# A change to a kernel

A Trainium2 kernel in raw Bass. Each change is traced through the code before it is run; then its result is given, and at the end why.

## The inputs

From the reference program:

~~~python
kernel_name = 'mk_hybrid_d1_jaxref_r8_6b6789'
~~~

The reference program's inputs, by name, type and shape:

~~~text
L0_attn_a_x: float32 [1, 2048, 128]
L0_attn_a_x_r: float32 [1, 1, 128]
L0_attn_a_x_w: float32 [1, 1, 128]
L0_attn_a_x_k: float32 [1, 1, 128]
L0_attn_a_x_v: float32 [1, 1, 128]
L0_attn_a_x_a: float32 [1, 1, 128]
L0_attn_a_x_g: float32 [1, 1, 128]
L0_attn_a_w0: float32 [1, 1, 128]
L0_attn_a_w1: float32 [128, 64]
L0_attn_a_w2: float32 [64, 128]
L0_attn_a_a0: float32 [1, 1, 128]
L0_attn_a_a1: float32 [128, 64]
L0_attn_a_a2: float32 [64, 128]
L0_attn_a_v0: float32 [1, 1, 128]
L0_attn_a_v1: float32 [128, 32]
L0_attn_a_v2: float32 [32, 128]
L0_attn_a_g1: float32 [128, 128]
L0_attn_a_g2: float32 [128, 128]
L0_attn_a_k_k: float32 [1, 1, 128]
L0_attn_a_k_a: float32 [1, 1, 128]
L0_attn_a_r_k: float32 [2, 64]
L0_attn_a_Wr: float32 [128, 128]
L0_attn_a_Wk: float32 [128, 128]
L0_attn_a_Wv: float32 [128, 128]
L0_attn_a_Wo: float32 [128, 128]
L0_attn_a_ln_w: float32 [128]
L0_attn_a_ln_b: float32 [128]
L0_attn_b_W_dq: float32 [64, 128]
L0_attn_b_W_uq: float32 [128, 64]
L0_attn_b_W_dkv: float32 [64, 128]
L0_attn_b_W_uk: float32 [128, 64]
L0_attn_b_W_uv: float32 [128, 64]
L0_attn_b_W_o: float32 [128, 128]
L0_ffn_ln1_g: float32 [128]
L0_ffn_ln1_b: float32 [128]
L0_ffn_ln2_g: float32 [128]
L0_ffn_ln2_b: float32 [128]
L0_ffn_Wq: float32 [128, 128]
L0_ffn_Wk: float32 [128, 128]
L0_ffn_Wv: float32 [128, 128]
L0_ffn_Wo: float32 [128, 128]
L0_ffn_Wg: float32 [128, 8]
L0_ffn_W1: float32 [8, 128, 512]
L0_ffn_b1: float32 [8, 512]
L0_ffn_W2: float32 [8, 512, 128]
L0_ffn_b2: float32 [8, 128]
~~~

## The kernel

This version passes the check below. Parts that the changes do not touch are left out, as marked.

~~~python
import concourse.bass as bass
import numpy as np
from concourse import mybir
from contextlib import ExitStack
F32 = mybir.dt.float32
BF16 = mybir.dt.bfloat16
ALU = mybir.AluOpType
ACT = mybir.ActivationFunctionType
AX = mybir.AxisListType
T, C = 2048, 128
P = 128
NT = T // P
NH, DH = 16, 8
BANK = 512
NB = T // BANK
PARTS = 3
ROWS = PARTS * PARTS * DH
MROW = 96
KROWS = MROW + PARTS
VW = 32
SLOTS = 3
MSLOTS = 3
# ... lines 23 to 28 stand in the diff
    USED.append(handle)
    return handle
def clear_semaphores(nc):
    with nc.Block() as block:
        @block.gpsimd
        def _(pool):
            for handle in USED:
                pool.sem_clear(handle)
    USED.clear()
def attention(nc, name, xT, wq, wk, wv, consts, out_yT, causal):
    SCALE = float(DH) ** -0.5
    ident_bf, mask_kq, mask_qk = consts["ident_bf"], consts["mask_kq_bf"], consts["mask_qk_bf"]
    zero_rows = consts["zero_rows"]
    qscr = nc.dram_tensor(name + "_qparts", (PARTS, P + DH, T), BF16, kind="Internal").ap()
    kscr = nc.dram_tensor(name + "_kparts", (PARTS, P + DH, T), BF16, kind="Internal").ap()
# ... lines 44 to 63 stand in the diff
                for n, (w, b) in enumerate(QK):
                    if n >= 4:
                        pe.wait_ge(split, n - 3)
                    nc.tensor.matmul(ps[n % 4][:, :], (wq, wk)[w][:, :], xT[:, b * BANK:(b + 1) * BANK],
                                     start=True, stop=True).then_inc(projected, 1)
                for b in range(NB):
                    n = len(QK) + b
                    pe.wait_ge(split, n - 3)
                    for j in range(4):
                        t = 4 * b + j
                        last = nc.tensor.matmul(ps[n % 4][:, j * P:(j + 1) * P], xT[:, t * P:(t + 1) * P], wv[:, :],
                                                start=True, stop=True)
                    last.then_inc(projected, 1)
            @block.scalar
            def _(act):
                for n, (w, b) in enumerate(QK):
                    cols = slice(b * BANK, (b + 1) * BANK)
                    act.wait_ge(projected, n + 1)
# ... lines 82 to 87 stand in the diff
                    nc.scalar.activation(
# ... lines 89 to 97 stand in the diff
                    cols = slice(b * BANK, (b + 1) * BANK)
                    dve.wait_ge(first, 2 * n + 1)
                    nc.vector.tensor_tensor(rest[:, n % 2, :], ps[n % 4][:, :], parts[:, w, 0, cols],
                                            ALU.subtract).then_inc(second, 1)
                    dve.wait_ge(first, 2 * n + 2)
                    nc.vector.tensor_tensor(parts[:, w, 2, cols], rest[:, n % 2, :], parts[:, w, 1, cols],
                                            ALU.subtract).then_inc(split, 1)
            @block.sync
# ... lines 106 to 165 stand in the diff
                def load(h, s):
                    for a in range(PARTS):
                        rows = slice(a * PARTS * DH, (a + 1) * PARTS * DH)
                        sp.dma_start(qa[rows, s, :], qscr[a, bass.ds(h * DH, DH), :].unsqueeze(1)
                                     .broadcast_to([DH, PARTS, T])).then_inc(loaded[s], 16)
                        sp.dma_start(ka[rows, s, :], kscr[:, bass.ds(h * DH, DH), :]
                                     .rearrange("b d t -> d b t")).then_inc(loaded[s], 16)
# ... lines 173 to 188 stand in the diff
                def head(h, u, first=False, last=False):
                    if not last:
                        if not first:
# ... lines 192 to 211 stand in the diff
                    if kt == 0 and half == 0:
                        pe.wait_ge(top_in, (h + 1) * PARTS * 16)
                    if half in halves(kt):
                        n = h * NHALF + AHEAD[kt] + halves(kt).index(half)
                        slot = SLOT_OF[kt, half]
                        pe.wait_ge(expd, n + 1)
                        for q0, q1 in blocks(kt, half):
                            diag = causal and q0 == kt * P
                            o = q0 - half * 1024
                            last = nc.tensor.matmul(sps[slot][:, o:o + q1 - q0], ka[0:KROWS, s, kt * P:(kt + 1) * P],
                                                    qa[0:KROWS, s, q0:q1], start=True, stop=not diag)
                            if diag:
                                last = nc.tensor.matmul(sps[slot][:, o:o + P], mask_kq[:, :], ident_bf[:, :],
                                                        start=False, stop=True)
                        last.then_inc(scored, 1)
                def weigh(h, s, kt):
                    pe.wait_ge(expd, 2 + h * NHALF + AHEAD[kt + 1])
# ... lines 229 to 235 stand in the diff
                        last = nc.tensor.matmul(ops[VW * g:VW * (g + 1), q0 - g * BANK:BANK],
                                                vh[:, s, kt * VW:(kt + 1) * VW], prob[:, kt % PSLOTS, q0:q1],
# ... lines 238 to 315 stand in the diff
                    nc.vector.tensor_tensor(top[:, 1, :], top[:, 0, :], topp[:, 0, :], ALU.subtract).then_inc(chain, 1)
                    dve.wait_ge(chain, h * 4 + 3)
                    nc.vector.tensor_copy(topp[:, 1, :], top[:, 1, :]).then_inc(chain, 1)
# ... lines 319 to 362 stand in the diff
def normalize(nc, name, src, dst, dstT, consts, gain=None, bias=None, dst_off=0):
    with ExitStack() as ctx:
        sb = lambda n, s, d: ctx.enter_context(nc.sbuf_tensor(name + n, s, d))
        sem = lambda n: semaphore(nc, ctx, name + n)
        stats = sb("stats", [P, NT, 6], F32)
        mv = sb("mv", [P, NT, 2], F32)
        veps = sb("veps", [P, NT], F32)
        dev = sb("dev", [P, NT], F32)
        inv = sb("inv", [P, NT], F32)
        ps = [ctx.enter_context(nc.psum_tensor(f"{name}ps{i}", [P, BANK], F32)) for i in range(4)]
        stat, root, normed, turned, moved = (sem(x) for x in ("stat", "root", "normed", "turned", "moved"))
        with nc.Block() as block:
            @block.vector
            def _(dve):
                for t in range(NT):
                    nc.vector.bn_stats(stats[:, t, :], src[:, t, :]).then_inc(stat, 1)
                dve.wait_ge(stat, NT)
                for t in range(NT):
                    nc.vector.bn_aggr(mv[:, t, :], stats[:, t, :]).then_inc(stat, 1)
                dve.wait_ge(stat, 2 * NT)
                nc.vector.tensor_scalar(veps[:, :], mv[:, :, 1], EPS_LN, None, ALU.add).then_inc(stat, 1)
                dve.wait_ge(root, 1)
                nc.vector.reciprocal(inv[:, :], dev[:, :]).then_inc(stat, 1)
                dve.wait_ge(stat, 2 * NT + 2)
                for t in range(NT):
                    nc.vector.tensor_scalar(dst[:, t, :], src[:, t, :], mv[:, t, 0:1], inv[:, t:t + 1],
                                            ALU.subtract, ALU.mult).then_inc(normed, 1)
                dve.wait_ge(normed, NT)
            @block.scalar
            def _(act):
                act.wait_ge(stat, 2 * NT + 1)
                nc.scalar.activation(dev[:, :], veps[:, :], ACT.Sqrt).then_inc(root, 1)
                if dstT is not None:
                    for b in range(NB):
                        act.wait_ge(turned, b + 1)
                        out = dstT[:, dst_off + b * BANK:dst_off + (b + 1) * BANK]
                        if gain is None:
                            nc.scalar.activation(out, ps[b][:, :], ACT.Copy).then_inc(moved, 1)
# ... lines 401 to 406 left out
                def _(pe):
                    for t in range(NT):
                        pe.wait_ge(normed, t + 1)
                        last = nc.tensor.transpose(ps[t // 4][:, (t % 4) * P:(t % 4 + 1) * P], dst[:, t, :],
                                                   consts["ident"])
                        if t % 4 == 3:
                            last.then_inc(turned, 1)
def project_add(nc, name, srcT, w, addend, dst, consts, also=None):
    with ExitStack() as ctx:
        sem = lambda n: semaphore(nc, ctx, name + n)
        ps = [ctx.enter_context(nc.psum_tensor(f"{name}ps{i}", [P, BANK], F32)) for i in range(4)]
        made, added = sem("made"), sem("added")
        with nc.Block() as block:
            @block.tensor
            def _(pe):
                for t in range(NT):
                    out = ps[t // 4][:, (t % 4) * P:(t % 4 + 1) * P]
                    if w is None:
                        last = nc.tensor.transpose(out, srcT[:, t * P:(t + 1) * P], consts["ident"])
                    else:
                        last = nc.tensor.matmul(out, srcT[:, t * P:(t + 1) * P], w[:, :], start=True, stop=True)
                    if t % 4 == 3:
                        last.then_inc(made, 1)
            @block.vector
            def _(dve):
                for b in range(NB):
                    dve.wait_ge(made, b + 1)
                    nc.vector.tensor_tensor(dst[:, 4 * b:4 * b + 4, :], ps[b][:, :].rearrange("p (t c) -> p t c", t=4),
                                            addend[:, 4 * b:4 * b + 4, :], ALU.add).then_inc(added, 1)
                dve.wait_ge(added, NB)
                if also is not None:
                    nc.vector.tensor_tensor(dst[:, :, :], dst[:, :, :], also[:, :, :], ALU.add).then_inc(added, 1)
                    dve.wait_ge(added, NB + 1)
def experts(nc, name, mT, wg, w1_d, b1T, w2_d, b2T, accT, consts):
    wscr = nc.dram_tensor(name + "_weights", (E_N, T), F32, kind="Internal").ap()
    loop = ExitStack()
    gelu = semaphore(nc, loop, name + "gelu")
    down = semaphore(nc, loop, name + "down")
    scaled = semaphore(nc, loop, name + "scaled")
    with ExitStack() as ctx:
        sb = lambda n, s, d: ctx.enter_context(nc.sbuf_tensor(name + n, s, d))
        sem = lambda n: semaphore(nc, ctx, name + n)
# ... lines 449 to 462 left out
        lps = ctx.enter_context(nc.psum_tensor(name + "lps", [P, NT, E_N], F32))
        wps = ctx.enter_context(nc.psum_tensor(name + "wps", [P, P], F32))
# ... lines 465 to 467 left out
        with nc.Block() as block:
            @block.tensor
            def _(pe):
                for t in range(NT):
                    last = nc.tensor.matmul(lps[:, t, :], mT[:, t * P:(t + 1) * P], wg[:, :], start=True, stop=True)
                last.then_inc(logits, 1)
                pe.wait_ge(ready, 1)
                nc.tensor.transpose(wps[:, :], wts[:, :, :].rearrange("p t e -> p (t e)"), consts["ident"])\
                    .then_inc(wt, 1)
            @block.scalar
            def _(act):
                act.wait_ge(step, 2)
                nc.scalar.activation(ex[:, :, :], lg[:, :, :], ACT.Exp).then_inc(expd, 1)
            @block.vector
            def _(dve):
# ... lines 483 to 485 left out
                nc.vector.reduce_max(mx[:, :], lps[:, :, :], AX.X).then_inc(step, 1)
# ... lines 487 to 489 left out
                nc.vector.reduce_sum(sm[:, :], ex[:, :, :], AX.X).then_inc(step, 1)
                dve.wait_ge(step, 3)
                nc.vector.reciprocal(rc[:, :], sm[:, :]).then_inc(step, 1)
                dve.wait_ge(step, 4)
                nc.vector.tensor_tensor(prob[:, :, :], ex[:, :, :], wide(rc[:, :]), ALU.mult).then_inc(step, 1)
# ... lines 495 to 503 left out
                nc.vector.reciprocal(r2[:, :], s2[:, :]).then_inc(step, 1)
# ... lines 505 to 509 left out
                for j in range(TOP):
                    nc.vector.tensor_tensor(pick[:, j, :, :], pick[:, j, :, :], wide(big[:, :, j]),
                                            ALU.mult).then_inc(step, 1)
# ... lines 513 to 515 left out
                nc.vector.tensor_tensor(wts[:, :, :], lg[:, :, :], wide(r2[:, :]), ALU.mult).then_inc(ready, 1)
# ... lines 517 to 519 left out
            def _(sp):
                for s in (gelu, down, scaled):
                    sp.sem_inc(s, 1)
                sp.wait_ge(wt_sb, 1)
                for t in range(NT):
                    sp.dma_start(wscr[:, t * P:(t + 1) * P], wT[t * E_N:(t + 1) * E_N, :]).then_inc(kept, 16)
                sp.wait_ge(kept, NT * 16)
    with loop as ctx:
        sb = lambda n, s, d: ctx.enter_context(nc.sbuf_tensor(name + n, s, d))
        sem = lambda n: semaphore(nc, ctx, name + n)
        w1 = sb("w1", [P, 2, F_N], F32)
        w2 = sb("w2", [P, 2, FC, C], F32)
        wb = sb("wb", [P, 2, T], F32)
        hid = sb("hid", [P, 2, FC, BANK], F32)
        part = sb("part", [P, 2, BANK], F32)
        b1p = sb("b1p", [P, 2 * FC], F32)
        hps = [ctx.enter_context(nc.psum_tensor(f"{name}h{i}", [P, BANK], F32)) for i in range(FC)]
        yps = [ctx.enter_context(nc.psum_tensor(f"{name}y{i}", [P, BANK], F32)) for i in range(2)]
        loaded = [sem("loaded0"), sem("loaded1")]
        up = sem("up")
        summed = sem("summed")
        with nc.Block() as block:
            @block.sync
            def _(sp):
                def load(e, u):
                    sp.dma_start(w1[:, u, :], w1_d[bass.ds(e, 1), :, :].rearrange("o c f -> (o c) f")).then_inc(loaded[u], 16)
                    sp.dma_start(w2[:, u, :, :], w2_d[bass.ds(e, 1), :, :].rearrange("o (k p) c -> (o p) k c", p=P)).then_inc(loaded[u], 16)
                    sp.dma_start(b1p[:, u * FC:(u + 1) * FC], b1T[:, bass.ds(e * FC, FC)]).then_inc(loaded[u], 16)
                    sp.dma_start(wb[:, u, :], wscr[bass.ds(e, 1), :].broadcast_to([P, T])).then_inc(loaded[u], 16)
                load(0, 0)
                load(1, 1)
                with sp.Fori(0, E_N // 2 - 1) as i:
# ... lines 552 to 555 left out
            def _(pe):
                def raise_(i, k):
                    u, b = divmod(k, NB)
                    if b == 0:
                        pe.wait_ge(loaded[u], (i + 1) * 64)
# ... lines 561 to 576 left out
                with pe.Fori(0, E_N // 2) as i:
# ... lines 578 to 584 left out
            def _(act):
                with act.Fori(0, E_N // 2) as i:
                    for k in range(2 * NB):
                        if k % NB == 0:
                            act.wait_ge(loaded[k // NB], (i + 1) * 64)
# ... lines 590 to 599 left out
            def _(dve):
                nc.vector.memset(accT[:, :], 0.0)
                with dve.Fori(0, E_N // 2) as i:
                    for k in range(2 * NB):
                        u, b = divmod(k, NB)
                        cols = slice(b * BANK, (b + 1) * BANK)
                        if k % NB == 0:
                            dve.wait_ge(loaded[u], (i + 1) * 64)
                        dve.wait_ge(down, i * 2 * NB + k + 2)
                        nc.vector.scalar_tensor_tensor(out=part[:, k % 2, :], in0=yps[k % 2][:, :],
                                                       scalar=b2T[:, bass.ds(i * 2 + u, 1)], in1=wb[:, u, cols],
                                                       op0=ALU.add, op1=ALU.mult).then_inc(scaled, 1)
                        dve.wait_ge(scaled, i * 2 * NB + k + 2)
                        nc.vector.tensor_tensor(accT[:, cols], accT[:, cols], part[:, k % 2, :], ALU.add).then_inc(summed, 1)
                dve.wait_ge(summed, E_N * NB)
HEADS, HS = 2, 64
L = 64
NCH = T // L
SUB = 4
PAIR = 2 * SUB
LEVELS = 6
EPS_GN = 0.00064
KAPPA = float(np.exp(-0.5))
# ... lines 623 to 625 left out
class Steps:
    def __init__(self, sem, names):
        self.sem, self.n = sem, len(names)
        self.at = {x: k + 1 for k, x in enumerate(names)}
# ... lines 630 to 633 left out
def time_mix(nc, x, xn1, scratch, W, col, consts):
    name = "R"
    outer = ExitStack()
    with outer:
        sbo = lambda n, s, d: outer.enter_context(nc.sbuf_tensor(name + n, s, d))
        rT, kT, vT, sg, aT, gT, kk, cum, rv = (sbo(n, [P, T], F32) for n in
                                                ("rT", "kT", "vT", "sg", "aT", "gT", "kk", "cum", "rv"))
        with ExitStack() as ctx:
            sb = lambda n, s, d: ctx.enter_context(nc.sbuf_tensor(name + n, s, d))
            sem = lambda n: semaphore(nc, ctx, name + n)
            diff = rv
            mix = {m: sb("mix_" + m, [P, T], F32) for m in MIXES}
# ... lines 646 to 649 left out
            ITEMS = [
# ... lines 651 to 658 left out
            with nc.Block() as block:
                @block.vector
                def _(dve):
                    nc.vector.tensor_tensor(diff[:, :], xn1[:, 0:T], xn1[:, 1:T + 1], ALU.subtract).then_inc(mixed, 1)
                    dve.wait_ge(mixed, 1)
                    for m in MIXES:
                        nc.vector.scalar_tensor_tensor(out=mix[m][:, :], in0=diff[:, :], scalar=col["x_" + m],
                                                       in1=xn1[:, 1:T + 1], op0=ALU.mult, op1=ALU.add).then_inc(mixed, 1)
# ... lines 667 to 681 left out
                def _(act):
                    n = 0
                    for w, src, width, dst, f, bias in ITEMS:
                        for b in range(NB):
                            act.wait_ge(made, n + 1)
                            extra = {} if bias is None else {"bias": col[bias]}
                            nc.scalar.activation(dst[:, b * BANK:(b + 1) * BANK], ps[n % 4][0:width, :], f, **extra)\
                                .then_inc(moved, 1)
                            n += 1
                    act.wait_ge(moved, n)
        chunk_sems = [semaphore(nc, outer, name + n) for n in ("pe", "act", "dve", "pool")]
        with ExitStack() as ctx:
            sb = lambda n, s, d: ctx.enter_context(nc.sbuf_tensor(name + n, s, d))
            sem = lambda n: semaphore(nc, ctx, name + n)
# ... lines 696 to 699 left out
            keep = sb("keep", [P, T], F32)
            ps = [ctx.enter_context(nc.psum_tensor(f"{name}pq{i}", [P, BANK], F32)) for i in range(8)]
            step, sums, rooted = sem("step"), sem("sums"), sem("rooted")
            with nc.Block() as block:
                @block.vector
                def _(dve):
                    nc.vector.tensor_scalar(kk[:, :], kT[:, :], col["k_k"], None, ALU.mult).then_inc(step, 1)
                    dve.wait_ge(step, 1)
                    nc.vector.tensor_tensor(sq[:, :], kk[:, :], kk[:, :], ALU.mult).then_inc(step, 1)
                    nc.vector.tensor_scalar(tmp[:, :], aT[:, :], 1.0, col["k_a"], ALU.subtract, ALU.mult).then_inc(step, 1)
                    dve.wait_ge(step, 3)
                    nc.vector.scalar_tensor_tensor(out=kT[:, :], in0=tmp[:, :], scalar=1.0, in1=kT[:, :],
                                                   op0=ALU.add, op1=ALU.mult).then_inc(step, 1)
                    dve.wait_ge(step, 4)
                    nc.vector.scalar_tensor_tensor(out=rk[:, :], in0=rT[:, :], scalar=col["r_k"], in1=kT[:, :],
                                                   op0=ALU.mult, op1=ALU.mult).then_inc(step, 1)
                    nc.vector.tensor_tensor(tmp[:, :], vT[:, :], vT[:, :], ALU.subtract).then_inc(step, 1)
                    dve.wait_ge(step, 6)
                    nc.vector.tensor_tensor(tmp[:, :], tmp[:, :], cum[:, :], ALU.mult).then_inc(step, 1)
                    dve.wait_ge(step, 7)
                    nc.vector.tensor_tensor(vT[:, :], vT[:, :], tmp[:, :], ALU.add).then_inc(step, 1)
                    nc.vector.memset(keep[:, :], 1.0).then_inc(step, 1)
                    dve.wait_ge(step, 9)
                    nc.vector.memset(keep[:, :].rearrange("p (n l) -> p n l", l=L)[:, :, 0:1], 0.0).then_inc(step, 1)
                    dve.wait_ge(step, 10)
                    nc.vector.tensor_tensor_scan(cum[:, :], keep[:, :], sg[:, :], 0.0, ALU.mult, ALU.add).then_inc(step, 1)
# ... lines 726 to 730 left out
                    nc.vector.reciprocal(sq[:, :], nrm[:, :]).then_inc(step, 1)
# ... lines 732 to 741 left out
                def _(pe):
                    for k, (src, at) in enumerate(((sq, 2), (rk, 5))):
                        pe.wait_ge(step, at)
                        for b in range(NB):
                            nc.tensor.matmul(ps[4 * k + b][:, :], consts["blockones"], src[:, b * BANK:(b + 1) * BANK],
                                             start=True, stop=True).then_inc(sums, 1)
                @block.sync
                def _(sp):
                    for s in chunk_sems:
                        sp.sem_inc(s, 1)
                @block.scalar
                def _(act):
                    for b in range(NB):
                        act.wait_ge(sums, b + 1)
                        nc.scalar.activation(nrm[:, b * BANK:(b + 1) * BANK], ps[b][:, :], ACT.Sqrt).then_inc(rooted, 1)
        ylocal = xn1[:, 0:T].rearrange("p (n i) -> p n i", n=NCH)
        with ExitStack() as ctx:
# ... lines 759 to 767 left out
            X, XT, T1 = sb("X", [P, PAIR, P]), sb("XT", [P, PAIR, P]), sb("T1", [P, PAIR, P])
# ... lines 769 to 772 left out
            S = sb("S", [P, PAIR + 1, HS])
# ... lines 774 to 794 left out
            half = lambda t, h: t[h * HS:(h + 1) * HS]
            with nc.Block() as block:
# ... lines 797 to 848 left out
                def _(dve):
                    with dve.Fori(0, NCH // PAIR) as i:
# ... lines 851 to 855 left out
                        for h in two:
                            last = nc.vector.tensor_tensor(half(B, h)[:, :, h * HS:(h + 1) * HS], ct(half(aT, h)[:, cols]),
# ... lines 858 to 860 left out
                        for h in two:
                            last = nc.vector.scalar_tensor_tensor(
# ... lines 863 to 866 left out
                        for h in two:
                            last = nc.vector.tensor_tensor(half(AR, h)[:, :, 1, h * HS:(h + 1) * HS], ct(half(rT, h)[:, cols]),
                                                           ct(half(eR, h)[:, :]), ALU.mult)
                        last.then_inc(DV.sem, 1)
                        for h in two:
                            last = nc.vector.tensor_tensor(half(K, h)[:, :, h * HS:(h + 1) * HS], ct(half(kT, h)[:, cols]),
                                                           ct(half(eK, h)[:, :]), ALU.mult)
                        last.then_inc(DV.sem, 1)
                        for n, dst, bank in (("MB", MB, 0), ("MK", MK, 2)):
                            for s in two:
                                dve.wait_ge(PE.sem, PE.of((n, s), i))
                                for j in range(2):
                                    c0 = s * SUB + 2 * j
                                    last = nc.vector.tensor_tensor(
# ... lines 881 to 912 left out
                            dve.wait_ge(PE.sem, PE.of(("S", c), i))
# ... lines 914 to 916 left out
                        dve.wait_ge(DV.sem, DV.of(("S", PAIR - 1), i))
# ... lines 918 to 924 left out
                def _(pe):
# ... lines 926 to 930 left out
                    with pe.Fori(0, NCH // PAIR) as i:
# ... lines 932 to 1010 left out
                        def output(c):
                            s = c // SUB
                            if c == 0:
                                dve(("Qs", 1))
                            out = Q[s][3][:, (c % SUB) * HS:(c % SUB + 1) * HS]
                            nc.tensor.matmul(out, Qs[:, c, :], S[:, c, :], start=True, stop=False)
                            nc.tensor.matmul(out, MB[:, c, 1, :], U0[:, c, :], start=False, stop=False)
                            nc.tensor.matmul(out, MK[:, c, 1, :], Vn[:, c, :], start=False, stop=True).then_inc(PE.sem, 1)
# ... lines 1019 to 1025 left out
        with ExitStack() as ctx:
# ... lines 1027 to 1033 left out
            step, rooted, spread, folded, turned, scaled, zeroed = (
# ... lines 1035 to 1037 left out
            with nc.Block() as block:
                @block.gpsimd
                def _(pool):
                    nc.gpsimd.memset(ybd[:], 0.0).then_inc(zeroed, 1)
                @block.vector
                def _(dve):
# ... lines 1044 to 1058 left out
                    for b in range(NB):
                        c = slice(b * PAIR, (b + 1) * PAIR)
                        for h in range(2):
                            rows = slice(h * HS, (h + 1) * HS)
                            last = nc.vector.tensor_tensor(ybd[rows, c, rows], cen[rows, c, :],
# ... lines 1064 to 1075 left out
                def _(act):
                    act.wait_ge(step, 6)
                    nc.scalar.activation(dev[:, :], var[:, :], ACT.Sqrt).then_inc(rooted, 1)
                    for b in range(NB):
                        act.wait_ge(folded, b + 1)
                        nc.scalar.activation(yT[:, b * BANK:(b + 1) * BANK], ps[b][:, :], ACT.Identity,
                                             bias=col["ln_b"], scale=col["ln_w"]).then_inc(turned, 1)
                @block.tensor
                def _(pe):
                    for b in range(NB):
                        pe.wait_ge(spread, b + 1)
                        for c in range(PAIR):
                            last = nc.tensor.matmul(ps[b][:, c * L:(c + 1) * L], ybd[:, b * PAIR + c, :], consts["eye2"][:, :],
                                                    start=True, stop=True)
                        last.then_inc(folded, 1)
# ... lines 1091 to 1095 left out
    same = (r // L) == (c // L)
# ... lines 1097 to 1109 left out
    return np.concatenate([np.asarray(table[n], np.float32) for n, _ in CONSTS], 1)
def constants(tab):
    at, k = {}, 0
    for n, w in CONSTS:
        at[n] = tab[:, k:k + w]
# ... lines 1115 to 1124 left out
        sb = lambda n, s: ctx.enter_context(nc.sbuf_tensor("L" + n, s, F32))
# ... lines 1126 to 1135 left out
            def _(pe):
                for n, (rows, dst, (a, b), after) in enumerate(STEPS):
                    if after:
                        pe.wait_ge(moved, after)
                    if b is None:
                        last = nc.tensor.transpose(ps[0:rows, n, 0:C], a[:, :], ident)
                    else:
                        last = nc.tensor.matmul(ps[0:rows, n, 0:C], a[:, :], b[:, :], start=True, stop=True)
                    last.then_inc(made, 1)
            @block.vector
            def _(dve):
                for n, (rows, dst, _, _) in enumerate(STEPS):
                    dve.wait_ge(made, n + 1)
                    nc.vector.tensor_copy(dst[:, :], ps[0:rows, n, 0:C]).then_inc(moved, 1)
                dve.wait_ge(moved, len(STEPS))
def build(nc, a, table, out):
# ... lines 1152 to 1157 left out
    with ExitStack() as ctx:
        sb = lambda n, s, dt=F32: ctx.enter_context(nc.sbuf_tensor(n, s, dt))
# ... lines 1160 to 1179 left out
        arrived, rows_in, tab_in, x_in, zeroed, turned, moved, zero_kept = (
            ctx.enter_context(nc.semaphore(n)) for n in
# ... lines 1182 to 1202 left out
            def _(act):
                act.dma_start(tab[:, :], table).then_inc(tab_in, 16)
                for tiles, src in ((W, mix_in), (M, mla_in), (G, ffn_in)):
                    for n, t in tiles.items():
                        act.dma_start(t[:, :], src[n]).then_inc(arrived, 16)
                act.wait_ge(arrived, 16 * (len(W) + len(M) + len(G)))
            @block.tensor
            def _(pe):
                pe.wait_ge(tab_in, 16)
                pe.wait_ge(rows_in, 16 * len(ROWS_IN))
                nc.tensor.transpose(cps[:, :], rows[:, :], consts["ident"][0:NR, 0:NR]).then_inc(turned, 1)
            @block.vector
            def _(dve):
                nc.vector.memset(zeros[:, :], 0.0).then_inc(zeroed, 1)
                nc.vector.memset(xT[:, 0:1], 0.0).then_inc(moved, 1)
                dve.wait_ge(tab_in, 16)
                for n in ("ident", "mask_kq", "mask_qk"):
                    to = consts["ident_bf" if n == "ident" else n + "_bf"]
                    nc.vector.tensor_copy(to[:, :], consts[n]).then_inc(moved, 1)
                dve.wait_ge(turned, 1)
                nc.vector.tensor_copy(cols[:, :], cps[:, :]).then_inc(moved, 1)
                dve.wait_ge(moved, 5)
# ... lines 1225 to 1252 left out
                def _(sp):
                    sp.dma_start(out.rearrange("o (t p) c -> (o p) t c", p=P), x[:, :, :]).then_inc(written, 16)
                    sp.wait_ge(written, 16)
# ... lines 1256 to 1272 left out
~~~

## The check

Each version is built for the chip and then run in the instruction-level simulator with its race detector on. The run must end, and the outputs must be finite and agree with the reference within bounds. A version can fail by a data race, a semaphore race, a deadlock, NaN or inf, wrong values, a read of memory that it has not written, or a refusal by the build. The simulator fills memory that was never written with NaN and refuses most reads of bytes that still belong to an earlier tile.

## Change 1, to the kernel above

~~~diff
--- before.py
+++ after.py
@@ -23,6 +23,8 @@
 PSLOTS = 4
 HEADS_PAD = NH + 1
 BIG = -1.0e30
+EARLY_FULL, EARLY_CAUSAL = 7, 8
+STEP_COST = 128
 USED = []
 def semaphore(nc, ctx, name):
     handle = ctx.enter_context(nc.semaphore(name))
@@ -44,20 +46,27 @@
     oscr = nc.dram_tensor(name + "_heads", (NH, 2 * DH, T), F32, kind="Internal").ap()
     heads = ExitStack()
     vstack = heads.enter_context(nc.sbuf_tensor(name + "vstack", [P, HEADS_PAD, NT, VW], F32))
+    qa = heads.enter_context(nc.sbuf_tensor(name + "qa", [P, SLOTS, T], BF16))
+    ka = heads.enter_context(nc.sbuf_tensor(name + "ka", [P, SLOTS, T], BF16))
+    topp = heads.enter_context(nc.sbuf_tensor(name + "topp", [P, P // NT, NT], BF16))
     expd = semaphore(nc, heads, name + "expd")
     weighed = semaphore(nc, heads, name + "weighed")
+    max_in = semaphore(nc, heads, name + "max_in")
     max_free = semaphore(nc, heads, name + "max_free")
     out_sb = semaphore(nc, heads, name + "out_sb")
     out_stored = semaphore(nc, heads, name + "out_stored")
+    divided = semaphore(nc, heads, name + "divided")
+    y_in = semaphore(nc, heads, name + "y_in")
     with ExitStack() as ctx:
         sb = lambda n, s, d: ctx.enter_context(nc.sbuf_tensor(name + n, s, d))
         sem = lambda n: semaphore(nc, ctx, name + n)
         parts = sb("parts", [P, 2, PARTS, T], BF16)
         rest = sb("rest", [P, 2, BANK], F32)
         ps = [ctx.enter_context(nc.psum_tensor(f"{name}pp{i}", [P, BANK], F32)) for i in range(4)]
-        projected, split, first, second, stored, padded, v_read, ones = (
-            sem(x) for x in ("projected", "split", "first", "second", "stored", "padded", "v_read", "ones"))
-        QK = [(w, b) for b in range(NB) for w in range(2)]
+        projected, split, first, second, q_stored, k_stored, padded, v_read, ones, filled = (
+            sem(x) for x in ("projected", "split", "first", "second", "q_stored", "k_stored", "padded", "v_read",
+                             "ones", "filled"))
+        QK = [(w, b) for w in range(2) for b in range(NB)]
         with nc.Block() as block:
             @block.tensor
             def _(pe):
@@ -82,6 +91,9 @@
                     nc.scalar.activation(parts[:, w, 0, cols], ps[n % 4][:, :], ACT.Copy).then_inc(first, 1)
                     act.wait_ge(second, n + 1)
                     nc.scalar.activation(parts[:, w, 1, cols], rest[:, n % 2, :], ACT.Copy).then_inc(first, 1)
+                act.wait_ge(split, len(QK))
+                for a in range(PARTS):
+                    act.dma_start(kscr[a, 0:P, :], parts[:, 1, a, :]).then_inc(k_stored, 16)
                 act.wait_ge(ones, 1)
                 for b in range(NB):
                     act.wait_ge(projected, len(QK) + b + 1)
@@ -89,9 +101,15 @@
                         vstack[:, 0:NH, 4 * b:4 * b + 4, 0:DH].rearrange("p h t d -> p t h d"),
                         ps[(len(QK) + b) % 4][:, :].rearrange("p (t h d) -> p t h d", t=4, h=NH),
                         ACT.Copy).then_inc(v_read, 1)
+                act.wait_ge(k_stored, PARTS * 16)
             @block.gpsimd
             def _(pool):
                 nc.gpsimd.memset(vstack[:, :, :, :], 1.0).then_inc(ones, 1)
+                nc.gpsimd.memset(qa[0:KROWS, :, :], 0.0).then_inc(filled, 1)
+                nc.gpsimd.memset(ka[0:MROW, :, :], 0.0).then_inc(filled, 1)
+                nc.gpsimd.memset(ka[MROW:KROWS, :, :], 1.0).then_inc(filled, 1)
+                nc.gpsimd.memset(topp[:, :, :], 0.0).then_inc(filled, 1)
+                pool.wait_ge(filled, 4)
             @block.vector
             def _(dve):
                 for n, (w, b) in enumerate(QK):
@@ -106,60 +124,77 @@
             def _(sp):
                 sp.sem_inc(expd, 2)
                 sp.sem_inc(weighed, PSLOTS)
+                sp.sem_inc(max_in, 1)
                 sp.sem_inc(max_free, 1)
                 sp.sem_inc(out_sb, 1)
                 sp.sem_inc(out_stored, 16)
+                sp.sem_inc(divided, 1)
+                sp.sem_inc(y_in, 16)
                 for scr in (qscr, kscr):
                     sp.dma_start(scr[:, P:P + DH, :], zero_rows[0:PARTS * DH, :]).then_inc(padded, 16)
-                sp.wait_ge(split, len(QK))
-                for w, scr in enumerate((qscr, kscr)):
-                    for a in range(PARTS):
-                        sp.dma_start(scr[a, 0:P, :], parts[:, w, a, :]).then_inc(stored, 16)
-                sp.wait_ge(stored, 2 * PARTS * 16)
+                sp.wait_ge(split, NB)
+                for a in range(PARTS):
+                    sp.dma_start(qscr[a, 0:P, :], parts[:, 0, a, :]).then_inc(q_stored, 16)
+                sp.wait_ge(q_stored, PARTS * 16)
                 sp.wait_ge(padded, 32)
+    def first_query(kt):
+        return kt * P if causal else 0
     def halves(kt):
-        lo = kt * P if causal else 0
-        return [h for h in range(2) if (h + 1) * 1024 > lo]
+        return [h for h in range(2) if (h + 1) * 1024 > first_query(kt)]
     def blocks(kt, half):
-        lo = kt * P if causal else 0
+        lo = first_query(kt)
         return [(max(lo, b * BANK), (b + 1) * BANK) for b in (2 * half, 2 * half + 1) if (b + 1) * BANK > lo]
     MAXES = [(qt, kb, min(BANK, (qt + 1) * P - kb * BANK) if causal else BANK)
              for qt in range(NT) for kb in range(NB) if not causal or kb * BANK <= qt * P]
     NM = len(MAXES)
-    per_step = 5 if not causal else 4
-    ORDER = ["m", "m", 0, "m", 1, "m", "weigh", "m"]
     NHALF = sum(len(halves(kt)) for kt in range(NT))
     SLOT_OF = {}
     for kt in range(NT):
         for half in halves(kt):
             SLOT_OF[kt, half] = len(SLOT_OF) % 2
     AHEAD = np.cumsum([0] + [len(halves(kt)) for kt in range(NT)]).tolist()
+    BEFORE = 1
+    EARLY = EARLY_CAUSAL if causal else EARLY_FULL
+    ITEMS = NM + 1
+    stream = ([(1, j) for j in range(EARLY, NM)] + [(2, j) for j in range(BEFORE)] + [(1, "turn")]
+              + [(2, j) for j in range(BEFORE, EARLY)])
+    def count(h, j):
+        if j == "turn":
+            return h * ITEMS + NM + BEFORE + 2
+        if j >= BEFORE:
+            return h * ITEMS + j + 2
+        return h * ITEMS + j + (2 if isinstance(h, int) and h == 0 else 1)
+    cost = lambda j: 250 if j == "turn" else 60 + MAXES[j][2]
+    done = np.cumsum([cost(j) for _, j in stream])
+    length = np.cumsum([T - first_query(kt) + STEP_COST for kt in range(NT)])
+    upto = [int(np.sum(done <= done[-1] * x / length[-1] + 1)) for x in length]
+    share = [stream[a:b] for a, b in zip([0] + upto, upto)]
     with heads as ctx:
         sb = lambda n, s, d: ctx.enter_context(nc.sbuf_tensor(name + n, s, d))
         sem = lambda n: semaphore(nc, ctx, name + n)
-        qa = sb("qa", [P, SLOTS, T], BF16)
-        ka = sb("ka", [P, SLOTS, T], BF16)
         vh = sb("vh", [P, SLOTS, NT * VW], F32)
         prob = sb("prob", [P, PSLOTS, T], F32)
         maxes = sb("maxes", [P, NT, NB], F32)
         top = sb("top", [P, 3, NT], F32)
-        topp = sb("topp", [P, P // NT, NT], BF16)
         toprow = sb("toprow", [P, P], BF16)
         osb = sb("osb", [P, BANK], F32)
+        sums = sb("sums", [P, 2, P], F32)
+        quot = sb("quot", [P, P], F32)
         sps = [ctx.enter_context(nc.psum_tensor(f"{name}s{i}", [P, 2 * BANK], F32)) for i in range(2)]
         mps = [ctx.enter_context(nc.psum_tensor(f"{name}m{i}", [P, BANK], F32)) for i in range(MSLOTS)]
         ops = ctx.enter_context(nc.psum_tensor(name + "o", [P, BANK], F32))
-        tps = mps[0][:, 0:P // 2].bitcast(BF16)
-        filled = sem("filled")
         loaded = [sem(f"loaded{s}") for s in range(SLOTS)]
         LOADS = 16 * (2 * PARTS + 2)
         scored = sem("scored")
-        max_in = sem("max_in")
         chain = sem("chain")
         top_split = sem("top_split")
-        top_t = sem("top_t")
-        top_row = sem("top_row")
         top_in = sem("top_in")
+        sums_in = sem("sums_in")
+        inverted = sem("inverted")
+        def bank(c):
+            return mps[(c - 1) % MSLOTS]
+        def bank_of(ahead, u, j):
+            return bank(count(u + ahead + SLOTS, j))
         with nc.Block() as block:
             @block.sync
             def _(sp):
@@ -173,16 +208,21 @@
                     sp.dma_start(qa[MROW:KROWS, s, :], zero_rows[0:PARTS, :]).then_inc(loaded[s], 16)
                     sp.dma_start(vh[:, s, :], vstack[:, bass.ds(h, 1), :, :].rearrange("p h t d -> p (h t d)")).then_inc(loaded[s], 16)
                 def tops(h, s):
-                    sp.wait_ge(top_row, h + 1)
+                    sp.wait_ge(max_free, count(h, "turn"))
                     for a in range(PARTS):
                         sp.dma_start(qa[MROW + a:MROW + a + 1, s, :].rearrange("o (t q) -> o t q", t=NT),
                                      toprow[a * NT:(a + 1) * NT, :]).then_inc(top_in, 16)
-                def store(h):
+                def spread(h):
                     sp.wait_ge(out_sb, h + 2)
                     for g in range(NB):
                         sp.dma_start(oscr[bass.ds(h, 1), :, g * BANK:(g + 1) * BANK].rearrange("o d t -> (o d) t"),
                                      osb[VW * g:VW * g + 2 * DH, :]).then_inc(out_stored, 16)
-                sp.wait_ge(filled, 4)
+                    sp.wait_ge(out_stored, 16 + (h + 1) * NB * 16)
+                    sp.dma_start(sums[:, :, :], oscr[bass.ds(h, 1), :, :].rearrange("o (k d) (c n) -> (o d c) k n", k=2, n=P))\
+                        .then_inc(sums_in, 16)
+                def keep(h):
+                    sp.wait_ge(divided, h + 2)
+                    sp.dma_start(out_yT[h * DH:(h + 1) * DH, :].rearrange("d (c n) -> d c n", n=P), quot[:, :]).then_inc(y_in, 16)
                 load(0, 0)
                 load(1, 1)
                 tops(0, 0)
@@ -192,20 +232,17 @@
                             sp.wait_ge(scored, NHALF * h)
                             sp.wait_ge(weighed, PSLOTS + NT * h)
                         load(h + 2, (u + 2) % SLOTS)
-                        if not first:
-                            store(h - 1)
+                    if not first:
+                        spread(h - 1)
+                        keep(h - 1)
+                    if not last:
                         tops(h + 1, (u + 1) % SLOTS)
-                    else:
-                        store(h - 1)
-                        store(h)
-                for u in range(SLOTS):
-                    head(u, u, first=(u == 0))
-                with sp.Fori(1, (NH - 1) // SLOTS) as i:
-                    for u in range(SLOTS):
-                        head(i * SLOTS + u, u)
+                for h in range(NH - 1):
+                    head(h, h % SLOTS, first=(h == 0))
                 head(NH - 1, 0, last=True)
-                sp.wait_ge(out_stored, 16 + NH * NB * 16)
-                sp.wait_ge(loaded[NH % SLOTS], (NH // SLOTS + 1) * LOADS)
+                spread(NH - 1)
+                keep(NH - 1)
+                sp.wait_ge(y_in, 16 + NH * 16)
             @block.tensor
             def _(pe):
                 def score(h, s, kt, half):
@@ -229,7 +266,7 @@
                     if kt == 0:
                         pe.wait_ge(out_sb, h + 1)
                     for g in range(NB):
-                        q0 = max(kt * P, g * BANK) if causal else g * BANK
+                        q0 = max(first_query(kt), g * BANK)
                         q1 = (g + 1) * BANK
                         if q0 >= q1:
                             continue
@@ -238,78 +275,93 @@
                                                 start=(kt == 0), stop=(kt == (4 * g + 3 if causal else NT - 1)),
                                                 tile_position=(0, VW * g))
                     last.then_inc(weighed, 1)
-                def maximum(h, s, j):
+                def item(h, s, j, out, free):
+                    if free > 0:
+                        pe.wait_ge(max_free, free)
+                    if j == "turn":
+                        pe.wait_ge(top_split, h + 1)
+                        nc.tensor.transpose(out[:, 0:P // 2].bitcast(BF16), topp[:, :, :].rearrange("p a t -> p (a t)"),
+                                            ident_bf[:, :]).then_inc(max_in, 1)
+                        return
                     qt, kb, n = MAXES[j]
                     diag = causal and kb * BANK + n == (qt + 1) * P
-                    pe.wait_ge(max_free, h * NM + 1 + max(0, j - MSLOTS + 1))
-                    m = nc.tensor.matmul(mps[j % MSLOTS][:, 0:n], qa[0:KROWS, s, qt * P:(qt + 1) * P],
+                    m = nc.tensor.matmul(out[:, 0:n], qa[0:KROWS, s, qt * P:(qt + 1) * P],
                                          ka[0:KROWS, s, kb * BANK:kb * BANK + n], start=True, stop=not diag)
                     if diag:
-                        m = nc.tensor.matmul(mps[j % MSLOTS][:, n - P:n], mask_qk[:, :], ident_bf[:, :],
+                        m = nc.tensor.matmul(out[:, n - P:n], mask_qk[:, :], ident_bf[:, :],
                                              start=False, stop=True)
                     m.then_inc(max_in, 1)
-                def transpose_top(h):
-                    pe.wait_ge(top_split, h + 1)
-                    nc.tensor.transpose(tps, topp[:, :, :].rearrange("p a t -> p (a t)"),
-                                        ident_bf[:, :]).then_inc(top_t, 1)
                 pe.wait_ge(loaded[0], LOADS)
-                for j in range(NM):
-                    maximum(0, 0, j)
-                transpose_top(0)
+                for h, j in [(0, j) for j in range(EARLY)] + [(h - 1, j) for h, j in stream]:
+                    if (h, j) == (1, 0):
+                        pe.wait_ge(loaded[1], LOADS)
+                    c = count(h, j)
+                    item(h, h, j, bank(c), c - MSLOTS)
                 score(0, 0, 0, 0)
                 score(0, 0, 0, 1)
                 def head(i, u, last=False):
-                    h, done = i * SLOTS + u, 0
-                    if not last:
-                        pe.wait_ge(loaded[(u + 1) % SLOTS], (i + (u + 1) // SLOTS + 1) * LOADS)
+                    h = i * SLOTS + u
                     for kt in range(NT):
-                        for part in ORDER:
-                            if part == "m":
-                                if not last and done < min(NM, (kt + 1) * per_step):
-                                    maximum(h + 1, (u + 1) % SLOTS, done)
-                                    done += 1
-                            elif part == "weigh":
+                        items = [] if last else list(share[kt])
+                        work = [0, 1, "weigh"]
+                        for k, part in enumerate(work):
+                            for ahead, j in items[len(items) * k // 3:len(items) * (k + 1) // 3]:
+                                if (ahead, j) == (2, 0):
+                                    pe.wait_ge(loaded[(u + 2) % SLOTS], (i + (u + 2) // SLOTS + 1) * LOADS)
+                                item(h + ahead, (u + ahead) % SLOTS, j, bank_of(ahead, u, j), count(h + ahead, j) - MSLOTS)
+                            if part == "weigh":
                                 weigh(h, u, kt)
                             elif kt + 1 < NT:
                                 score(h, u, kt + 1, part)
                             elif not last:
                                 score(h + 1, (u + 1) % SLOTS, 0, part)
-                        if not last and kt == NT - 3:
-                            transpose_top(h + 1)
                 with pe.Fori(0, (NH - 1) // SLOTS) as i:
                     for u in range(SLOTS):
                         head(i, u)
                 head((NH - 1) // SLOTS, 0, last=True)
             @block.scalar
             def _(act):
-                def head(h):
+                def output(h):
+                    act.wait_ge(out_stored, 16 + h * NB * 16)
+                    act.wait_ge(weighed, PSLOTS + (h + 1) * NT)
+                    nc.scalar.activation(osb[:, :], ops[:, :], ACT.Copy).then_inc(out_sb, 1)
+                def head(h, first=False):
                     for kt in range(NT):
                         act.wait_ge(weighed, h * NT + kt + 1)
                         for half in halves(kt):
                             n = h * NHALF + AHEAD[kt] + halves(kt).index(half)
-                            q0 = max(half * 1024, kt * P if causal else 0)
+                            q0 = max(half * 1024, first_query(kt))
                             q1 = (half + 1) * 1024
                             act.wait_ge(scored, n + 1)
                             nc.scalar.activation(prob[:, kt % PSLOTS, q0:q1],
                                                  sps[SLOT_OF[kt, half]][:, q0 - half * 1024:1024],
                                                  ACT.Exp, scale=SCALE).then_inc(expd, 1)
-                with act.Fori(0, NH) as h:
+                        if kt == 0 and not first:
+                            output(h - 1)
+                head(0, first=True)
+                with act.Fori(1, NH) as h:
                     head(h)
+                output(NH - 1)
             @block.vector
             def _(dve):
-                def maxima(h):
-                    for j, (qt, kb, n) in enumerate(MAXES):
-                        dve.wait_ge(max_in, h * NM + j + 1)
-                        nc.vector.reduce_max(maxes[:, qt, kb:kb + 1], mps[j % MSLOTS][:, 0:n], AX.X).then_inc(max_free, 1)
-                    dve.wait_ge(max_free, (h + 1) * NM + 1)
+                def item(h, j, src, c):
+                    dve.wait_ge(max_in, c)
+                    if j == "turn":
+                        nc.vector.tensor_copy(toprow[:, :], src[:, 0:P // 2].bitcast(BF16)).then_inc(max_free, 1)
+                        return
+                    qt, kb, n = MAXES[j]
+                    nc.vector.reduce_max(maxes[:, qt, kb:kb + 1], src[:, 0:n], AX.X).then_inc(max_free, 1)
+                    if j == NM - 1:
+                        split_maxima(h, c)
+                def split_maxima(h, c):
+                    dve.wait_ge(max_free, c)
                     if causal:
-                        for k, g in enumerate(range(NB)):
+                        for g in range(NB):
                             r = nc.vector.tensor_reduce(top[:, 0, 4 * g:4 * g + 4], maxes[:, 4 * g:4 * g + 4, 0:g + 1],
                                                         axis=AX.X, op=ALU.max, negate=True)
-                        r.then_inc(chain, 1)
                     else:
-                        nc.vector.tensor_reduce(top[:, 0, :], maxes[:, :, :], axis=AX.X, op=ALU.max,
-                                                negate=True).then_inc(chain, 1)
+                        r = nc.vector.tensor_reduce(top[:, 0, :], maxes[:, :, :], axis=AX.X, op=ALU.max, negate=True)
+                    r.then_inc(chain, 1)
                     dve.wait_ge(chain, h * 4 + 1)
                     nc.vector.tensor_copy(topp[:, 0, :], top[:, 0, :]).then_inc(chain, 1)
                     dve.wait_ge(chain, h * 4 + 2)
@@ -319,44 +371,27 @@
                     dve.wait_ge(chain, h * 4 + 4)
                     nc.vector.tensor_tensor(topp[:, 2, :], top[:, 1, :], topp[:, 1, :], ALU.subtract)\
                         .then_inc(top_split, 1)
-                    dve.wait_ge(top_t, h + 1)
-                    nc.vector.tensor_copy(toprow[:, :], tps).then_inc(top_row, 1)
-                def output(h, first=False):
-                    if not first:
-                        dve.wait_ge(out_stored, 16 + h * NB * 16)
-                    dve.wait_ge(weighed, PSLOTS + (h + 1) * NT)
-                    nc.vector.tensor_copy(osb[:, :], ops[:, :]).then_inc(out_sb, 1)
-                nc.vector.memset(topp[:, :, :], 0.0).then_inc(filled, 1)
-                nc.vector.memset(qa[0:KROWS, :, :], 0.0).then_inc(filled, 1)
-                nc.vector.memset(ka[0:MROW, :, :], 0.0).then_inc(filled, 1)
-                nc.vector.memset(ka[MROW:KROWS, :, :], 1.0).then_inc(filled, 1)
-                dve.wait_ge(filled, 1)
-                maxima(0)
-                maxima(1)
-                with dve.Fori(0, NH - 2) as h:
-                    output(h)
-                    maxima(h + 2)
-                output(NH - 2)
-                output(NH - 1)
-    with ExitStack() as ctx:
-        sb = lambda n, s, d: ctx.enter_context(nc.sbuf_tensor(name + n, s, d))
-        sem = lambda n: semaphore(nc, ctx, name + n)
-        num = sb("num", [P, T], F32)
-        den = sb("den", [P, T], F32)
-        read, inverse, divided = sem("read"), sem("inverse"), sem("divided")
-        with nc.Block() as block:
-            @block.sync
-            def _(sp):
-                for h in range(NH):
-                    sp.dma_start(num[h * DH:(h + 1) * DH, :], oscr[h, 0:DH, :]).then_inc(read, 16)
-                    sp.dma_start(den[h * DH:(h + 1) * DH, :], oscr[h, DH:2 * DH, :]).then_inc(read, 16)
-            @block.vector
-            def _(dve):
-                dve.wait_ge(read, 2 * NH * 16)
-                nc.vector.reciprocal(den[:, :], den[:, :]).then_inc(inverse, 1)
-                dve.wait_ge(inverse, 1)
-                nc.vector.tensor_tensor(out_yT[:, :], num[:, :], den[:, :], ALU.mult).then_inc(divided, 1)
-                dve.wait_ge(divided, 1)
+                def divide(h):
+                    dve.wait_ge(sums_in, (h + 1) * 16)
+                    nc.vector.reciprocal(sums[:, 1, :], sums[:, 1, :]).then_inc(inverted, 1)
+                    dve.wait_ge(inverted, h + 1)
+                    dve.wait_ge(y_in, 16 + h * 16)
+                    nc.vector.tensor_tensor(quot[:, :], sums[:, 0, :], sums[:, 1, :], ALU.mult).then_inc(divided, 1)
+                def head(i, u, first=False):
+                    h = i * SLOTS + u
+                    for n, (ahead, j) in enumerate(stream):
+                        if n == len(stream) // 2 and not first:
+                            divide(h - 1)
+                        item(h + ahead, j, bank_of(ahead, u, j), count(h + ahead, j))
+                for h, j in [(0, j) for j in range(EARLY)] + [(h - 1, j) for h, j in stream]:
+                    item(h, j, bank(count(h, j)), count(h, j))
+                for u in range(SLOTS):
+                    head(0, u, first=(u == 0))
+                with dve.Fori(1, (NH - 1) // SLOTS) as i:
+                    for u in range(SLOTS):
+                        head(i, u)
+                divide(NH - 2)
+                divide(NH - 1)
 E_N, F_N, TOP = 8, 512, 2
 FC = F_N // P
 EPS_LN = 1e-5
~~~

### Trace

1. Hunks in order.
- Constants `EARLY_FULL, EARLY_CAUSAL = 7, 8` and `STEP_COST`.
- `qa`, `ka` and `topp` move into `heads`. New semaphores are `max_in`, `divided`, `y_in`, `q_stored`, `k_stored`, `filled`, `sums_in` and `inverted`. `QK` becomes w-major.
- ACT stores `kscr` after `split >= len(QK)` and waits on `k_stored`.
- The memsets of `qa`, `ka` and `topp` move to GpSimd.
- SP presets `max_in` 1, `divided` 1 and `y_in` 16, and stores `qscr` after `split >= NB`. `stream`, `count`, `share`, `bank`, `sums` and `quot` are new.
- SP: `tops` waits on `max_free`, `spread` and `keep` are new, the loop is unrolled, and the final `loaded` wait is gone.
- `first_query` enters `weigh`.
- PE `item` replaces `maximum` and `transpose_top`. `output` moves to ACT. DVE gets `item`, `split_maxima` and `divide`.
- The final division block is removed.

2. First block. With w-major `QK`, n = 0..3 are q, so `split >= 4` covers all of `parts[:, 0]`. Part 2 is written by the `split` instruction, and parts 0 and 1 were waited on through `first`. `split >= 8` covers k. The fills end in `pool.wait_ge(filled, 4)`, which stands in for the removed `sp.wait_ge(filled, 4)`. The new memsets start at partitions 0 and 96 and touch disjoint rows of `ka`. `q_stored` and `k_stored` are each waited at their full 48.

3. Counts. Full: NM = 64, ITEMS = 65. Causal: NM = 4·(1+2+3+4) = 40, ITEMS = 41. The issue order is head 0 j = 0..NM-1, then (1,0), (0,turn), (1,1) and so on.
- count(0,j) = j+2, giving 2..NM+1.
- count(1,0) = ITEMS+1 = NM+2.
- count(0,turn) = NM+3.
- count(1,1) = ITEMS+3 = NM+4.
- count(1,NM-1) = 2NM+2, count(2,0) = 2NM+3, count(1,turn) = 2NM+4.

The counts are consecutive. With preset 1, the first item raises `max_in` to 2 = c, so `dve.wait_ge(max_in, c)` matches, and after item c `max_free` equals c.

4. Banks. `bank(c)` is `(c-1) % 3`. PE waits `max_free >= c-3`, which is the DVE read of the previous user of that bank. For c = 2 and 3 the wait is skipped, and for c = 4 the preset meets it. `bank_of` uses head u+ahead+3, and h differs from that by a multiple of 3, so the count differs by a multiple of 3·ITEMS and the bank is the same. Does the int special case misfire? In the loops h+ahead ≥ 1, so `h == 0` arises only in the prologue. `upto[-1]` equals the stream length because done ≤ done[-1]+1, so PE and DVE issue the same items.

5. Last trips. PE runs h = 0..14 with items up to (16, EARLY-1). Head 16 reads slot 1 after `loaded[1] >= (4+1+1)·LOADS`. Slot 1 is loaded for heads 1, 4, 7, 10, 13 and 16, six loads, the last being `load(16, 1)` at h = 14. This PE wait replaces the removed SP wait. Head 16 reads the padded rows 128..135 and `vstack` head 16 (1.0), all written. DVE covers the same 15 streams plus the prologue.

6. Does an early item read `qa` while `tops` writes it? Item (h+2, j) uses slot (u+2)%3, which is distinct from the slots of h and h+1. `tops(h+1)` writes rows 96..98 of the slot of h+1 after `max_free >= count(h+1,"turn")`, which follows every maximum of h+1. Item (h+2, 0) in between uses another slot. `load(h+2)` overwrites the slot of h-1 after `scored >= NHALF·h` and `weighed >= PSLOTS+NT·h`, which follow all reads by h-1.

7. `maxes`. Items (h+1, j) overwrite `maxes[:, qt, kb]` after `split_maxima(h)` has read it. The reduce is followed by `dve.wait_ge(chain, h*4+1)`, so the next `reduce_max` is ordered. Earlier writes are covered by `wait_ge(max_free, c)`. `topp` for h+1 is rewritten after DVE has waited `max_in` for turn h, which was PE's read. The turn waits `top_split >= h+1`.

8. Does the turn copy of h+1 overwrite `toprow` before `tops(h)` has read it? PE's turn of h+1 lies in PE head h, after `score(h, 0, 0)`, which waits `top_in >= (h+1)·48`. For head 0 the prologue `score(0,0,0,0)` waits the same way. DVE copies after `max_in`, which closes it. `top_in` increments for h+1 are issued only after that turn, so the threshold cannot be met by a mix.

9. Output chain.
- `output(h)` waits `out_stored >= 16+64h` (spread h-1 has read `osb`) and `weighed` of head h.
- The `oscr` stores complete under `16+(h+1)·64` before the `sums` load.
- Does `spread(h)` overwrite `sums` while `divide(h-1)` reads it? On SP, `keep(h-1)` precedes it and waits `divided >= h+1`, which the multiply of `divide(h-1)` raises (preset 1 plus h divides).
- `quot` is rewritten after `y_in >= 16+16h`, meaning `keep(h-1)` has landed.
- The reciprocal is followed by the `inverted` wait.
- `weigh(h, 0)` waits `out_sb >= h+1`, which is `output(h-1)`.

10. Layout. `o (k d) (c n) -> (o d c) k n`: d = 8, c = 16, d stride 2048 = 16·128, so (d c) merges to 128 rows. k = 0 is the numerator and k = 1 the denominator, as in the old `num` and `den`. `keep` writes `out_yT[8h:8h+8]` as d, c, n, with dim 0 on partitions and later dims inside the row. Source partition d·16+c matches in element order. The passing `tops` pairs a [1,16,128] destination with a [16,128] source. Whether the builder takes [8,16,128] against [128,128] is not stated by the Trainium skill.

11. Deadlock question. SP head h runs load(h+2), spread(h-1), keep(h-1), tops(h+1).
- load(h+2) needs PE head h-1 to finish. That includes `score(h,0,0)`, which needs tops(h), issued in SP head h-1.
- ACT in head h does the kt 0 exps, then `output(h-1)`, which needs `weighed` of h-1 and spread(h-2).
- `divide(h-1)` sits at the midpoint of DVE stream h and needs spread(h-1), which needs only `output(h-1)`. PE head h can proceed to that point, since `weigh(h,0)` needs only the same `output(h-1)`.
- keep(h-1) then passes, and tops(h+1) waits on the turn later in the same stream (index NM-EARLY+1, past the midpoint). The preceding item (2,0) needs load(h+2), already issued.
- Is the turn issued on PE before `score(h+1,0,0)` at kt = 15? Full: total cost 64·572+250 = 36858, turn done at 58·572+250 = 33426, or 90.7%, below 15/16, so it falls in kt 14. Causal: lengths total 17408+2048 = 19456 and the last step is 256, so kt ≤ 14 covers 98.7%. Seven items follow the turn, so it is well inside that.
- At the end, `divide(14)` and `divide(15)` pair with keep(14) and keep(15), and `y_in` reaches 16+256.

12. `sps`: `score(h,1,0)` waits `expd`, which ACT raises before `output`, so there is no cycle. ACT reads `ops` while PE uses other banks, and PE's next write to `ops` waits on `out_sb`. PSUM use is 4+3+1 = 8 banks, unchanged. SBUF in the first block grows by 24 KiB, and the removed block frees `num` and `den`. The total cannot be formed from the printed lines.

13. No fault is found. The riskiest new accesses are the `sums` reload, closed by `sp.wait_ge(divided, h + 2)` in the preceding `keep`, and the shared `mps` banks, closed by `wait_ge(max_free, free)`. The residual risks are a build refusal over the `keep` shapes or SBUF space. The forecast is a pass.

Verdict before the run: it passes the check (chance of passing: 70 in 100).

### Result

The version failed with a data race.

~~~text
RaceCondition: Serialization hazard (Pool instruction with Q7 core 6 writing SBUF partitions 96-111 then Pool instruction with Q7 core 0 writing SBUF partitions 96-111): the earlier instruction is Pool instruction #72 and engine Pool is only synchronized with Pool instructions through #70 when the current instruction issues; two Q7 cores both reading, or both writing, the same 16 SBUF partitions at the same time can corrupt data and hang the Pool engine (seen on trn2 hardware). Make the Pool engine wait for the earlier instruction's completion before it issues the current one.
Earlier instruction:
I-1946 :  PL Memset out=[dt.bfloat16@Fqa_set:[[6144, 99], [1, 6144]]] mode=Const constant=0  update:S[Ffilled]++1
Current instruction:
I-1948 :  PL Memset out=[dt.bfloat16@Fka_set+589824:[[6144, 3], [1, 6144]]] mode=Const constant=16256  update:S[Ffilled]++1
~~~

## Trying a fix

The message pairs two Pool memsets. The earlier is #72, the zero fill of `qa[0:KROWS]`: it starts at partition 0, so core 6 has partitions 96-111. The current one fills 3 rows of `ka[MROW:KROWS]` with 1.0: it starts at 96, so core 0 has those partitions. Pool is synchronized only through #70, as its sole wait comes after all the fills. Moving the fills from DVE to Pool set this off. Disjoint rows of `ka` do not help, because cores share partitions. The `topp` memset behind it, core 6 again, has the same fault the other way round, and so has the `vstack` memset in front. The repair needs completions between the two mappings. Putting `topp` first lets one stop before the row fill, on `filled` 3 and `ones` 1, serve all.

~~~diff
--- before.py
+++ after.py
@@ -108,6 +108,8 @@
                 nc.gpsimd.memset(qa[0:KROWS, :, :], 0.0).then_inc(filled, 1)
                 nc.gpsimd.memset(ka[0:MROW, :, :], 0.0).then_inc(filled, 1)
+                nc.gpsimd.memset(topp[:, :, :], 0.0).then_inc(filled, 1)
+                pool.wait_ge(ones, 1)
+                pool.wait_ge(filled, 3)
                 nc.gpsimd.memset(ka[MROW:KROWS, :, :], 1.0).then_inc(filled, 1)
-                nc.gpsimd.memset(topp[:, :, :], 0.0).then_inc(filled, 1)
                 pool.wait_ge(filled, 4)
             @block.vector
~~~

Every Pool fill that starts at partition 0 completes before the one that starts at 96, and the final wait for 4 completes that one before the block ends. `ones` still reaches 1 and `filled` still reaches 4, so no count elsewhere moves and no cycle appears. The risk is a later fault that the early stop hid, in the new streams of items, the shared banks or the `sums` reload; the trace's counts there hold up, so a pass is more likely than not. Chance of passing: 77 in 100.

The patched version passed the check.

The run confirms that the reordered fills and the two waits clear the hazard, and that the faults the forecast feared do not show; the patched version was not run on a chip. The patch cures the fault and keeps the fills on GpSimd. It gives up the overlap of the row fill with the fills before it. The wait as it serves `topp` was not tested alone, so it is not proven needed by a run. The try's remark on disjoint rows of `ka` needs a limit: `ka[0:MROW]` covers partitions 0-95 and `ka[MROW:KROWS]` starts at 96, so these two fills share no group of 16 partitions and were not a faulty pair. The row fill clashes with the fills of `vstack`, `qa` and `topp`, and the wait for `filled` 3 takes in the `ka[0:MROW]` fill as well.

## Why change 1 failed

The deciding rule comes from the message: two Q7 cores must not both write the same 16 SBUF partitions at once, here even in different tensors. The Trainium skill's "GPSIMD Engine Reference" adds that consecutive Pool instructions are no barrier between cores.

In the passing kernel these fills ran on VectorE, where no Q7 cores are involved.

The message reports corruption and hangs on trn2; no chip run is shown.

The trace in hindsight. Step 2 went wrong: "The new memsets start at partitions 0 and 96 and touch disjoint rows of `ka`." That sentence is true, but the step compared bytes within one tensor and assumed that disjoint bytes make Pool neighbours safe. It also took `pool.wait_ge(filled, 4)` as enough, although that wait orders only what comes after it, not the fills against each other.

The printed code held the move from `nc.vector` to `nc.gpsimd`, the start partitions and the missing wait. The skill's warning about consecutive Pool instructions was never raised; closing the case also needed the write-write rule that the message states.

Step 13's "No fault is found" is therefore false. Step 1 also lists `max_in` and `filled` as new semaphores, while the removed lines `max_in = sem("max_in")` and `filled = sem("filled")` show that they existed and only moved; this has no part in the fault. The counts of steps 3 to 5 and 11 recount correctly. The trace named no second fault, and the `keep` shapes it doubted are unchanged in the patched version, which passed.

To carry over. For Pool compute instructions, and so whenever work moves to GpSimd, list each instruction's start partitions and the 16-partition groups it reads and writes, across all tensors. Where two instructions both write, or both read, the same group through different cores, the Pool engine must have waited for the earlier one's completion before it issues the later one. The same holds where the later one reads bytes that a different core wrote.
